# A change to a kernel

A Trainium2 kernel in raw Bass. Each change is traced through the code before it is run; then its result is given, and at the end why.

## The inputs

From the reference program:

~~~python
kernel_name = 'mk_flamingo_gated_d2_seqx_r4_7173f2'
~~~

The reference program's inputs, by name, type and shape:

~~~text
x: float32 [16, 128, 256]
ctx_1024: float32 [16, 128, 256]
mask_Bx1xS2_bk0: bool [16, 1, 128]
g_xattn: float32 [2]
g_ffn: float32 [2]
L0_ffn_Wg: float32 [256, 8]
L0_ffn_W_in: float32 [8, 256, 1024]
L0_ffn_W_out: float32 [8, 512, 256]
L1_xattn_Wq: float32 [256, 256]
L1_xattn_bq: float32 [256]
L1_xattn_Wk: float32 [256, 256]
L1_xattn_bk: float32 [256]
L1_xattn_Wv: float32 [256, 256]
L1_xattn_bv: float32 [256]
L1_ffn_gate_w: float32 [8, 256]
L1_ffn_w1: float32 [8, 256, 1024]
L1_ffn_w2: float32 [8, 1024, 256]
~~~

## The kernel

This version passes the check below. Parts that the changes do not touch are left out, as marked.

~~~python
import math
from contextlib import ExitStack
import numpy as np
import concourse.bass as bass
from concourse import mybir
ALU = mybir.AluOpType
ACT = mybir.ActivationFunctionType
AX = mybir.AxisListType
F32 = mybir.dt.float32
F32R = mybir.dt.float32r
BF16 = mybir.dt.bfloat16
F16 = mybir.dt.float16
# ... lines 13 to 15 left out
P = 128
NB, S, D = 16, 128, 256
T = NB * S
DC = D // P
E, K = 8, 2
QB = 4
NQ = NB // QB
QN = QB * P
NG = K * NB
F0 = 512
F1 = 1024
CAP = math.ceil(K * T / E * 1.25)
CT = CAP // P
TILES0 = E * CT
PAIRS = (CT + 1) // 2
WIDE1 = 2 * P
FULL1 = K * T // WIDE1
PAIRS1 = FULL1 + E - 1
NA = max(TILES0, 2 * PAIRS1)
SLOTS1 = 4
GROUPS = 4
HALF = CAP // 2
FB0 = F0 // P
FB1 = F1 // P
PIECES = 4
# ... lines 41 to 44 left out
WIN = DC * 2 * F0
WOUT0 = F0 // P * D
WOUT1 = F1 // P * D
# ... lines 48 to 54 left out
CF_W = _at
CB = {"before": (0, P), "ones": (P, 2 * P)}
# ... lines 57 to 63 stand in the diff
    def put(name, value):
        f[:, slice(*CF[name])] = value
    put("ident", np.eye(P))
# ... lines 67 to 80 left out
def build(nc, x, ctxt, mask, g_xattn, g_ffn, wg0, w_in, w_out, wq, bq, wk, bk, wvT, wv, bvc, bv, wg1T, w1, w2, cf_d, out):
    with ExitStack() as ctx:
        def sb(name, shape, dt=F32):
            return ctx.enter_context(nc.sbuf_tensor(name, shape, dt))
        def sem(name):
            return ctx.enter_context(nc.semaphore(name))
        xn_rows = [nc.dram_tensor(f"xn_rows{layer}", [T, width], F32) for layer, width in ((0, D), (1, DG))]
        y_rows = nc.dram_tensor("y_rows", [K * T + NA * P, D], F32)
        cf = sb("cf", [P, CF_W])
        cb = sb("cb", [P, CB_W], BF16)
        warm = sb("warm", [P, 2])
        number_table = sb("number_table", [P, P, PART], F16)
        slot16, low16, high16 = (sb(n, [P, NG], F16) for n in ("slot16", "low16", "high16"))
# ... lines 94 to 96 left out
        vv = sb("vv", [P, NB, D])
        xn = sb("xn", [P, 2, QB, D])
        xT = sb("xT", [P, DC, QN])
# ... lines 100 to 106 stand in the diff
        qT = flat(cx[:, 2 * QB:3 * QB, :]).rearrange("p (c n) -> p c n", c=DC)
# ... lines 108 to 114 stand in the diff
        bqbk = sb("bqbk", [P, DC])
        q_bias = sb("q_bias", [P, DC])
# ... lines 117 to 123 stand in the diff
        tg = sb("tg", [P, 4])
        tg2 = sb("tg2", [P, 1])
# ... lines 126 to 130 left out
        rstd = sb("rstd", [P, 1 + 3 * NQ, QB])
# ... lines 132 to 138 left out
        loc = sb("loc", [P, E, NG])
        sm = sb("sm", [P, 8, NG])
        smi = sb("smi", [P, 4, NG], I32)
        rr = sb("rr", [P, 4, NB])
# ... lines 143 to 153 stand in the diff
        row_o = sb("row_o", [P, NA], I32)
        gates = sb("gates", [P, NG])
        gate_rows = sb("gate_rows", [P, NB, K])
        second = sb("second", [P, NA])
        slot_gate = sb("slot_gate", [P, NA])
# ... lines 159 to 165 left out
        def context_at(q):
            return cT_all[:, :, q * QN:(q + 1) * QN]
# ... lines 168 to 176 left out
        PA, PB, PC, PD = psum("PA"), psum("PB"), psum("PC"), psum("PD")
# ... lines 178 to 180 left out
        wvg_psum = PA[:, 0, 0:(DC + 1) * E]
        def c(name):
            return cf[:, CF[name][0]:CF[name][1]]
        ident, decay = c("ident"), c("decay")
        before, ones_b = (cb[:, a:b] for a, b in (CB["before"], CB["ones"]))
# ... lines 186 to 191 left out
        def pair_at(x, pair):
            at = tiles_of(pair)
# ... lines 194 to 201 left out
        def yk(q, k):
            return ((ys[:, 0:QB, :], ys[:, QB:2 * QB, :]),
                    (xg[:, 2 * CT - QB:2 * CT, :], ring[:, 0:QB * D].rearrange("p (b d) -> p b d", b=QB)))[q % 2][k]
        cf_in, cb_ready, g_in, small_in, mask_in = (sem(n) for n in (
            "cf_in", "cb_ready", "g_in", "small_in", "mask_in"))
        wg_in, square0_ready, table_ready = sem("wg_in"), sem("square0_ready"), sem("table_ready")
        square1_ready, coef1_ready = sem("square1_ready"), sem("coef1_ready")
        xn1_ready = [sem(f"xn1_ready{q}") for q in range(NQ)]
        x_in = [sem(f"x_in{q}") for q in range(NQ)]
        ctx_in = [sem(f"ctx_in{q}") for q in range(NQ)]
# ... lines 212 to 221 stand in the diff
        coef_ready, xn0_ready, wide_ready, pad_ready = (sem(n) for n in (
# ... lines 223 to 225 left out
        xn_out0 = [sem("xn_out0a"), sem("xn_out0b")]
        xn_out1 = [sem("xn_out1a"), sem("xn_out1b")]
        chain = sem("dve_chain")
        e_arg, e_ready = sem("e_arg"), sem("e_ready")
        oh_ready, rank_done, map_ready, map_done = (sem(n) for n in ("oh_ready", "rank_done", "map_ready", "map_done"))
        oha_ready, slot_ready = sem("oha_ready"), sem("slot_ready")
        cum_ready, totals_done = sem("cum_ready"), sem("totals_done")
        rows_ready = sem("rows_ready")
        win_in, wout_in = [[sem(f"{n}{layer}") for layer in (0, 1)] for n in ("win_in", "wout_in")]
        win_hi, win_lo, wout_hi, wout_lo = [[sem(f"{n}{layer}") for layer in (0, 1)] for n in (
# ... lines 236 to 240 left out
        y0_done, y0_evac, ys0_free = sem("y0_done"), sem("y0_evac"), sem("ys0_free")
# ... lines 242 to 252 left out
        g1_in = [sem(f"g1_in{p}") for p in range(SLOTS1)]
# ... lines 254 to 276 stand in the diff
                if 0 <= q < NQ:
                    EV2[n, q] = len(EV2) + 1
        VAR, ROOT, COEF, XN = {}, {}, {}, {}
# ... lines 280 to 297 left out
        def piece_in(w, n):
            return w[:, 0:WIN].rearrange("p (k f) -> p k f", k=DC)[:, :, n * 2 * P:(n + 1) * 2 * P]
        def piece_out(w, n):
            return w[:, WIN + n * WOUT1 // PIECES:WIN + (n + 1) * WOUT1 // PIECES]
        def pair1(x, par):
            return flat(x[:, :, :])[:, par * DC * WIDE1:(par + 1) * DC * WIDE1]
# ... lines 304 to 310 stand in the diff
            return engine.value_load(first_i[0:1, 0:1], min_val=0, max_val=32)
        block = ctx.enter_context(nc.Block())
        @block.sync
        def _(sp):
            for q in range(NQ):
                sp.dma_start(xs[:, q * QB:(q + 1) * QB, :],
                             x[q * QB:(q + 1) * QB].rearrange("b p d -> p b d")).then_inc(x_in[q], 16)
# ... lines 318 to 331 stand in the diff
            sp.dma_start(wv_rows, wv.rearrange("(c p) d -> p c d", p=P)).then_inc(wv_in, 16)
            sp.dma_start(mask8[:, :], mask.rearrange("b o s -> (b o s)").partition_broadcast(P)).then_inc(mask_in, 16)
            def load(layer, wanted, first):
                src, n = ((w_in_v, w_out_v), (w1_v, w2_v))[layer][1 - first], (DC, (FB0, FB1)[layer])[1 - first]
                dst = raw[:, 0:WIN] if first else raw[:, WIN:WIN + (WOUT0, WOUT1)[layer]]
                sp.dma_start(dst.rearrange("p (c f) -> p c f", c=n), src[wanted])\
                    .then_inc((win_in if first else wout_in)[layer], 16)
            load(0, 0, False)
            sp.wait_ge(zero_ready, 1)
            for n in range(K * NQ):
                sp.dma_start(tiles(y_rows, n * QN, QB), ys[:, 0:QB, :]).then_inc(zero_out, 16)
            sp.wait_ge(ret_done, NQ)
            load(0, 0, True)
            for q in range(NQ):
                sp.wait_ge(xn1_ready[q], 1)
                sp.dma_start(tiles(xn_rows[0], q * QN, QB), xn[:, q % 2]).then_inc(xn_out0[q % 2], 16)
            sp.wait_ge(xt0_done, PAIRS)
            for e in range(1, E):
                for hi, lo, first in ((win_hi[0], win_lo[0], True), (wout_hi[0], wout_lo[0], False)):
                    sp.wait_ge(hi, 2 * e)
                    sp.wait_ge(lo, 2 * e)
                    load(0, e, first)
            def fetch(q):
                for k in range(K):
                    sp.dma_start(yk(q, k), tiles(y_rows, k * T + q * QN, QB)).then_inc(y_in[q], 16)
            for hi, lo, first in ((win_hi[0], win_lo[0], True), (wout_hi[0], wout_lo[0], False)):
                sp.wait_ge(hi, 2 * E)
                sp.wait_ge(lo, 2 * E)
# ... lines 360 to 386 left out
        def _(pool):
# ... lines 388 to 397 left out
            pool.tensor_copy(cb[:, :], cf[:, CF["before"][0]:CF["ones"][1]]).then_inc(cb_ready, 1)
            pool.wait_ge(small_in, 16 * 7)
            pool.tensor_tensor(bqbk[:, :], bqk[:, 0, :], bqk[:, 1, :], ALU.mult).then_inc(wide_ready, 1)
            for k in range(DC):
                pool.tensor_tensor(bv_wide[:, k, :], c("ones"), bqk[:, 2, k:k + 1].broadcast_to([P, P]),
                                   ALU.mult).then_inc(wide_ready, 1)
            for q in range(NQ):
                m = place(1, q)
# ... lines 406 to 419 stand in the diff
            def gather0(e, behind=None):
                for t in range(CT):
                    s = (e % 2) * CT + t
                    if behind is not None:
                        pool.wait_ge(hid0_done, behind * STEPS0 + t + 2)
                    pool.indirect_dma_start(xg[:, s, :], None, xn_rows[0].ap(), bass.IndirectOffsetOnAxis(
                        ap=row_x[:, e % E * CT + t:e % E * CT + t + 1], axis=0)).then_inc(g0_in[s], 16)
# ... lines 427 to 449 left out
            def share(q):
                pool.wait_ge(y_in[q], 32)
                n = q * QB + QB - 1
                rows = [yk(q, k)[:, QB - 1, :] for k in range(K)]
                for k in range(K):
                    ins = pool.tensor_tensor(rows[k], rows[k], gates[:, k * NB + n:k * NB + n + 1]
                                             .broadcast_to([P, D]), ALU.mult)
                for k in range(K):
                    ins.then_inc(pool_chain, 1)
                    pool.wait_ge(pool_chain, (q - 1) * K + k + 1)
# ... lines 460 to 466 stand in the diff
            early, last = slice(0, NB - QB), slice(NB - QB, NB)
# ... lines 468 to 471 left out
            for q in (NQ - 2, NQ - 1):
                m = place(3, q)
                pool.wait_ge(sd_ready, ROOT[3, q])
# ... lines 475 to 536 left out
        def _(act):
# ... lines 538 to 556 left out
            def context_out(q):
                act.wait_ge(evac_ready, EV1["cT", q])
                act.activation(context_at(q), turned_at(q)[:, :, :], ACT.Copy).then_inc(evac_done, 1)
            def sums_out():
                act.wait_ge(evac_ready, EV1["s", 0])
                act.activation(flat(wg_mean[:, :, :]), wg_sum, ACT.Copy, scale=-1.0 / D).then_inc(evac_done, 1)
            def weights_out():
                act.wait_ge(evac_ready, EV1["w", 0])
                for k in range(DC):
                    act.activation(wqkT[:, k, :], PC[:, 1 - k, 0:D], ACT.Copy)
                    act.activation(q_bias[:, k:k + 1], q_bias_psum[k], ACT.Copy)
                    act.activation(wg[:, 1, k, E:E + 1], key_bias_psum[k], ACT.Copy, scale=SCALE)
# ... lines 569 to 582 stand in the diff
                    ins = act.activation(junk1[:, b, :], xs[:, q * QB + b, :], ACT.Square,
                                         bias=lg[:, q * QB + b, E:E + 1], accum_out=mv[:, place(1, q), b, 1:2])
                ins.then_inc(square1_ready, 1)
# ... lines 586 to 606 left out
            root1(2)
# ... lines 608 to 615 stand in the diff
                act.activation(whi[:, k * 2 * F0:(k + 1) * 2 * F0], raw[:, k * 2 * F0:(k + 1) * 2 * F0], ACT.Copy)\
                    .then_inc(win_hi[0], 1)
            def wout0(e, k):
                act.wait_ge(wout_in[0], e * 16 + 16)
                act.activation(whi[:, wout_half(k)], raw[:, wout_half(k)], ACT.Copy).then_inc(wout_hi[0], 1)
            def xt0(e, pair):
                act.wait_ge(xt0_done, e * PAIRS + pair + 1)
                act.activation(pair_at(xhi, pair), bank0(pair), ACT.Copy).then_inc(xt0_hi, 1)
# ... lines 624 to 637 left out
            def evac0(par, e, tiles_now):
                for t in tiles_now:
                    act.wait_ge(y0_done, e * CT + t + 1)
                    act.wait_ge(ys0_free, e * CT + t + 1)
                    act.activation(ys[:, par * CT + t, :], PD[:, (par * CT + t) % 2, 0:D], ACT.Copy)\
                        .then_inc(y0_evac, 1)
# ... lines 644 to 659 left out
            act.sem_inc(y0_evac, 2)
# ... lines 661 to 665 left out
            with act.Fori(0, E // 2 - 1) as i:
                for par in (1, 0):
                    e = i * 2 + 2 - par
# ... lines 669 to 683 stand in the diff
            def queries_out(q):
                act.wait_ge(evac2_ready, EV2["qT", q])
                for k in range(DC):
                    ins = act.activation(qT[:, k, :], PB[:, k, :], ACT.Identity, bias=q_bias[:, k:k + 1])
                ins.then_inc(evac2_done, 1)
            def exponents(q):
                act.wait_ge(sc_ready, q + 1)
                for b in range(QB):
                    ins = act.activation(prb[:, b, :], scores_at(q)[:, b * S:(b + 1) * S], ACT.Exp,
                                         bias=att[:, q % 2, 1, b:b + 1], scale=SCALE,
                                         accum_out=att[:, q % 2, 2, b:b + 1])
                ins.then_inc(exp_done, 1)
            def shares_turned(q):
                act.wait_ge(evac2_ready, EV2["pT", q])
                act.activation(pT[:, :, :], PA[:, 1, :].rearrange("p (b s) -> p b s", b=QB), ACT.Copy)\
                    .then_inc(evac2_done, 1)
            def last_norm(q):
# ... lines 701 to 706 stand in the diff
                rows_turned(t)
# ... lines 708 to 827 left out
        def _(dve):
            links = [0]
            def link(ins):
                links[0] += 1
                ins.then_inc(chain, 1)
                dve.wait_ge(chain, links[0])
# ... lines 834 to 865 left out
            def retained(q):
# ... lines 867 to 871 left out
                dve.sem_inc(ret_used, 1)
            def added(q):
                xq = flat(xs[:, q * QB:(q + 1) * QB, :])
                link(dve.tensor_tensor(xq, xq, flat(xn0[q % 2]), ALU.add))
                dve.sem_inc(x1_ready, 1)
            def normalised1(q):
                m = place(1, q)
                dve.wait_ge(coef1_ready, q + 1)
                dve.wait_ge(xn_out0[q % 2], 16 * (q // 2))
                for b in range(QB):
                    ins = dve.tensor_scalar(xn[:, q % 2, b, :], xs[:, q * QB + b, :], rstd[:, m, b:b + 1],
                                            nmr[:, m, b:b + 1], ALU.mult, ALU.add)
                ins.then_inc(xn1_ready[q], 1)
            norm0(0)
            dve.wait_ge(ctx_in[0], 16)
            dve.tensor_tensor(cx2[:, 0], cx[:, 0:QB, :], cx[:, 0:QB, :], ALU.mult).then_inc(square0_ready, 1)
            coefs(0, 0)
# ... lines 889 to 893 left out
            dve.wait_ge(evac_done, EV1["s", 0])
# ... lines 895 to 938 left out
            def turned_slots(layer):
                dve.wait_ge(map_done, layer + 1)
                link(dve.tensor_copy(row_y[:, :], slot))
                link(dve.tensor_scalar(row_x[:, :], row_y[:, :], T - 1, None, ALU.bitwise_and))
# ... lines 943 to 962 stand in the diff
            dve.wait_ge(rank_done, 1)
            pick()
# ... lines 965 to 971 stand in the diff
            link(dve.tensor_tensor(lg[:, :, 0:E], lg[:, :, 0:E], top[:, :, 0:1].broadcast_to([P, NB, E]), ALU.subtract))
            of_token = root_of(1)
            link(dve.tensor_tensor(lg[:, :, 0:E], lg[:, :, 0:E], of_token.unsqueeze(2).broadcast_to([P, NB, E]), ALU.mult))
            link(dve.tensor_tensor(rr[:, 0, :], top[:, :, 1], top[:, :, 0], ALU.subtract))
            link(dve.tensor_tensor(rr[:, 0, :], rr[:, 0, :], of_token, ALU.mult))
            dve.sem_inc(e_arg, 1)
# ... lines 978 to 983 left out
            dve.sem_inc(target0_ready, 1)
# ... lines 985 to 1063 left out
            def split1(before_it, hi_done, done, piece, now=range(PIECES)):
                for n in now:
                    dve.wait_ge(hi_done, before_it + n + 1)
                    low(piece(wlo, n), piece(raw, n), piece(whi, n)).then_inc(done, 1)
            def combine(q):
                dve.wait_ge(y_in[q], 32)
                for k in range(K):
                    for b in range(QB - 1 if q else QB):
                        n = q * QB + b
                        ins = dve.scalar_tensor_tensor(xs[:, n, :], yk(q, k)[:, b, :],
                                                       gates[:, k * NB + n:k * NB + n + 1], xs[:, n, :],
                                                       ALU.mult, ALU.add)
                    link(ins)
                if q:
# ... lines 1078 to 1089 stand in the diff
                quad = slice(q * QB, (q + 1) * QB)
                link(dve.tensor_tensor(lg[:, quad, 0:E], logits[:, quad, 0:E],
                                       sd[:, place(2, q), :].unsqueeze(2).broadcast_to([P, QB, E]), ALU.mult))
                link(dve.tensor_tensor(part_lg[:, :, :], mixed[:, quad, :],
                                       att[:, q % 2, 3, :].unsqueeze(2).broadcast_to([P, QB, E]), ALU.mult))
                dve.sem_inc(lg_used, 1)
                link(dve.tensor_tensor(lg[:, quad, 0:E], lg[:, quad, 0:E], part_lg[:, :, :], ALU.add))
            def attended(q):
                dve.wait_ge(pv_done, q + 1)
                for b in range(QB):
                    xb = xs[:, q * QB + b, :]
                    n = q - NQ + 2
                    ins = dve.scalar_tensor_tensor(xb, PC[:, b // 2, (b % 2) * D:(b % 2 + 1) * D],
# ... lines 1103 to 1111 left out
            def highest(q):
# ... lines 1113 to 1117 left out
                dve.sem_inc(sc_ready, 1)
# ... lines 1119 to 1121 left out
                link(dve.tensor_scalar(att[:, q % 2, 3, :], att[:, q % 2, 3, :], tg[:, 1:2], None, ALU.mult))
            def joined(q):
# ... lines 1124 to 1140 stand in the diff
                highest(t)
# ... lines 1142 to 1223 left out
            def xt1(par, p):
                dve.wait_ge(xt1_hi, p + 1)
                low(pair1(xlo, par), PB[:, par, :], pair1(xhi, par)).then_inc(xt1_lo, 1)
            def evac1(par, p):
                dve.wait_ge(y1_done, p * GROUPS + GROUPS * 2)
                for t in range(2):
# ... lines 1230 to 1237 stand in the diff
            def step(par, p, more=2):
# ... lines 1239 to 1274 left out
        def _(pe):
# ... lines 1276 to 1280 left out
            def product(dst, lhs, rhs):
                for k, (a, b) in enumerate(zip(lhs, rhs)):
                    mm = pe.matmul(dst, a, b, start=(k == 0), stop=(k == len(lhs) - 1))
                return mm
# ... lines 1285 to 1298 left out
            def busy(count, at=PC[:, 0, 0:P]):
                for n in range(count):
                    pe.matmul(at, ident, decay, start=True, stop=True)
# ... lines 1302 to 1328 left out
            def value_weights():
                pe.wait_ge(wv_in, 16)
                pe.wait_ge(wg_ready, 1)
                for k in range(DC):
                    product(wvg_psum[:, k * E:(k + 1) * E], [wv_rows[:, m, k * P:(k + 1) * P] for m in range(DC)],
                            [wg[:, 1, m, 0:E] for m in range(DC)])
                pe.wait_ge(wide_ready, 1 + DC)
                product(wvg_psum[:, DC * E:(DC + 1) * E], [bv_wide[:, m, :] for m in range(DC)],
                        [wg[:, 1, m, 0:E] for m in range(DC)]).then_inc(evac_ready, 1)
            def context(q):
                pe.wait_ge(ctx_in[q], 16)
                if q >= 1:
                    pe.wait_ge(evac_done, EV1["cT", 0] if q == 1 else EV1["v", 1])
                else:
                    pe.wait_ge(evac_done, EV1["xT", NQ - 1])
                turn(cx[:, q * QB:(q + 1) * QB, :], turned_at(q)).then_inc(evac_ready, 1)
            def rows(q):
                pe.wait_ge(x1_ready, q + 1)
# ... lines 1347 to 1376 stand in the diff
            rows(0)
# ... lines 1378 to 1390 left out
            def ranks(layer):
                pe.wait_ge(oh_ready, layer + 1)
                pe.matmul(PD[:, 1, 0:E * NG], before, flat(oh[:, :, :]), start=True, stop=False)
                pe.wait_ge(cum_ready, layer + 1)
                pe.matmul(PD[:, 0, 288:288 + E], ones_b, cum[:, :, NG - 1], start=True, stop=True)\
                    .then_inc(totals_done, 1)
                pe.matmul(PD[:, 1, 0:E * NG], ones_b, flat(cum[:, :, :]), start=False, stop=True).then_inc(rank_done, 1)
# ... lines 1398 to 1405 stand in the diff
                mm.then_inc(map_done, 1)
            weights(0)
# ... lines 1408 to 1419 stand in the diff
                    for a, b in ((lhs_hi, rhs_hi), (lhs_hi, rhs_lo), (lhs_lo, rhs_hi)):
                        mm = pe.matmul(dst, a[k], b[k], start=(first and k == 0 and a is lhs_hi and b is rhs_hi),
                                       stop=(last and k == n - 1 and a is lhs_lo))
                return mm
            def xt0(i, par, e, pair, filler=0):
                if pair == 2:
                    pe.wait_ge(xt0_lo, e * PAIRS + 1)
                for t in tiles_of(pair):
                    s = par * CT + t
                    pe.wait_ge(g0_in[s], i * 16 + 16)
                    for k in range(DC):
                        mm = pe.transpose(bank0(pair)[:, t - tiles_of(pair)[0], k, :], xg[:, s, k * P:(k + 1) * P], ident)
# ... lines 1432 to 1465 left out
            def expert0(i, par, e):
# ... lines 1467 to 1481 left out
                xt0(i + par, 1 - par, e + 1, 1)
# ... lines 1483 to 1491 stand in the diff
                for par in range(2):
                    expert0(i, par, i * 2 + par)
# ... lines 1494 to 1509 stand in the diff
            def queries(t):
                pe.wait_ge(evac2_done, EV2["xT2", t])
                for m in range(DC):
                    mm = product(PB[:, m, :], [wqkT[:, k, m * P:(m + 1) * P] for k in range(DC)],
                                 [xT[:, k, :] for k in range(DC)])
                mm.then_inc(evac2_ready, 1)
            def shares_turned(q):
# ... lines 1517 to 1519 left out
                for b in range(QB):
                    mm = pe.transpose(PA[:, 1, b * S:(b + 1) * S], prb[:, b, :], ident)
# ... lines 1522 to 1529 stand in the diff
                pe.matmul(scores_at(t), ident16[:, :], mask_at[:, t * QN:(t + 1) * QN], start=True, stop=False)
                pe.wait_ge(evac2_done, EV2["qT", t])
                for b in range(QB):
                    for k in range(DC):
                        mm = pe.matmul(scores_at(t)[:, b * S:(b + 1) * S], qT[:, k, b * P:(b + 1) * P],
                                       cT[:, k, b * P:(b + 1) * P], start=False,
                                       stop=(b == QB - 1 and k == DC - 1))
                mm.then_inc(sc_done, 1)
            def mixed(q):
# ... lines 1539 to 1541 left out
                for b in range(QB):
                    n = NB * (E + 1) + (q * QB + b) * E
                    mm = pe.matmul(PD[:, 0, n:n + E], pT[:, b, :], vg[:, q * QB + b, :], start=True, stop=True)
                mm.then_inc(lg_done, 1)
            def attended(q):
# ... lines 1547 to 1553 stand in the diff
                mm.then_inc(pv_done, 1)
# ... lines 1555 to 1586 left out
            def hid1(par, p, g):
# ... lines 1588 to 1591 left out
                for n in range(2):
                    f = 2 * g + n
                    mm = exact(PA[:, g % 2, n * WIDE1:(n + 1) * WIDE1],
                               *([w[:, k * F1 + f * P:k * F1 + (f + 1) * P] for k in range(DC)] for w in (whi, wlo)),
                               *([pair1(v, par)[:, k * WIDE1:(k + 1) * WIDE1] for k in range(DC)] for v in (xhi, xlo)))
                mm.then_inc(hid1_done, 1)
            def out1(par, p, g):
                pe.wait_ge(h1_lo, p * GROUPS + g + 1)
                pe.wait_ge(wout_lo[1], (p + 1) * PIECES + g + 1)
# ... lines 1601 to 1610 stand in the diff
                out1(par, p, 0)
# ... lines 1612 to 1635 left out
def flat(ap):
    return ap.rearrange("p a b -> p (a b)")
# ... lines 1638 to 1665 left out
~~~

## The check

Each version is built for the chip and then run in the instruction-level simulator with its race detector on. The run must end, and the outputs must be finite and agree with the reference within bounds. A version can fail by a data race, a semaphore race, a deadlock, NaN or inf, wrong values, a read of memory that it has not written, or a refusal by the build. The simulator fills memory that was never written with NaN and refuses most reads of bytes that still belong to an earlier tile.

## Change 1, to the kernel above

~~~diff
--- before.py
+++ after.py
@@ -57,7 +57,8 @@
 CB_W = 2 * P
 MAP_PARTS = 4
 MAP_BLOCKS = 2
-PART = NG // MAP_PARTS
+PART = 2
+PAIRS_OF_GROUPS = NG // PART
 def constants():
     f = np.zeros((P, CF_W), np.float32)
     r = np.arange(P)
@@ -100,7 +101,8 @@
         h1 = flat(cT_all[:, :, :])[:, 0:GROUPS * 512]
         raw = sb("raw", [P, WIN + WOUT1])
         cx2 = raw[:, 0:2 * QB * D].rearrange("p (n b d) -> p n b d", n=2, b=QB)
-        whi, wlo = (sb(n, [P, WIN + WOUT1], F32R) for n in ("whi", "wlo"))
+        w_parts = sb("w_parts", [P, 2, WIN + WOUT1], F32R)
+        whi, wlo = (w_parts[:, n, :] for n in range(2))
         xhi, xlo = (sb(n, [P, DC, CAP], F32R) for n in ("xhi", "xlo"))
         hhi, hlo = (sb(n, [P, FB0 * CAP], F32R) for n in ("hhi", "hlo"))
         mask_at = flat(cx[:, 0:QB, :]).bitcast(BF16)
@@ -108,7 +110,8 @@
         xg = sb("xg", [P, 2 * CT, D])
         ys = sb("ys", [P, 2 * CT, D])
         mask8 = sb("mask8", [P, NB * S], U8)
-        wqkv = sb("wqkv", [P, 3, DC, D])
+        wqkv = sb("wqkv", [P, 2, DC, D])
+        wvx = sb("wvx", [P, DC, D + E])
         bqk = sb("bqk", [P, 3, DC])
         bvb = sb("bvb", [P, D])
         wg = sb("wg", [P, 2, DC, E + 1])
@@ -117,7 +120,7 @@
         row_term = sb("row_term", [P, 1])
         ident16 = sb("ident16", [P, P], BF16)
         wg_mean = sb("wg_mean", [P, 2, E])
-        wvg = sb("wvg", [P, DC + 1, E])
+        vg_bias = sb("vg_bias", [P, E])
         vg = sb("vg", [P, NB, E])
         part_lg = sb("part_lg", [P, QB, E])
         gts = sb("gts", [P, 4])
@@ -143,11 +146,11 @@
         xflat = flat(xg[:, :, :])
         xg1 = [xflat[:, n * DG:(n + 1) * DG] for n in range(SLOTS1)]
         rhs_a = xflat[:, 0:MAP_BLOCKS * NA * NG // 2].bitcast(F16)\
-            .rearrange("p (m a g) -> p m a g", m=MAP_PARTS, g=PART)
+            .rearrange("p (m a g) -> p m a g", m=PAIRS_OF_GROUPS, g=PART)
         by_slot, oha = (rhs_a[:, :, n * NA:(n + 1) * NA, :] for n in range(MAP_BLOCKS))
         ring = sb("ring", [P, NG * NA])
         ga = ring[:, 0:4 * HALF].rearrange("p (n c) -> p n c", n=4)
-        ohb = flat(ys[:, :, :])[:, 0:NG * P // 2].bitcast(F16).rearrange("p (m n g) -> p m n g", m=MAP_PARTS, n=P)
+        ohb = flat(ys[:, :, :])[:, 0:NG * P // 2].bitcast(F16).rearrange("p (m n g) -> p m n g", m=PAIRS_OF_GROUPS, n=P)
         inv = ring[:, 4 * HALF:4 * HALF + 4 * NA].rearrange("p (n a) -> p n a", a=NA)
         row_y = sb("row_y", [P, NA], I32)
         row_x = sb("row_x", [P, NA], I32)
@@ -212,10 +215,9 @@
         zero_ready, zero_out = sem("zero_ready"), sem("zero_out")
         sq_ready, ret_done, ret_used = sem("sq_ready"), sem("ret_done"), sem("ret_used")
         evac_ready, evac_done = sem("evac_ready"), sem("evac_done")
-        v_ready = sem("v_ready")
+        v_ready, values2_ready, last_values_out = (sem(n) for n in ("v_ready", "values2_ready", "last_values_out"))
         a_done, row_read = sem("a_done"), sem("row_read")
-        wv_in, wg_ready, x1_ready, vg_done, vg_ready = (sem(n) for n in (
-            "wv_in", "wg_ready", "x1_ready", "vg_done", "vg_ready"))
+        wv_in, wg_ready, x1_ready, vg_ready = (sem(n) for n in ("wv_in", "wg_ready", "x1_ready", "vg_ready"))
         var_ready, sd_ready = sem("var_ready"), sem("sd_ready")
         mean_ready, square_ready = sem("mean_ready"), sem("square_ready")
         ln_ready, root2_ready = sem("ln_ready"), sem("root2_ready")
@@ -254,23 +256,21 @@
         s1_out = [sem(f"s1_out{p}") for p in range(2)]
         xt1_done, xt1_hi, xt1_lo, hid1_done, silu_done = (sem(n) for n in (
             "xt1_done", "xt1_hi", "xt1_lo", "hid1_done", "silu_done"))
-        h1_hi, h1_lo, y1_done, y1_evac, ys1_free = (sem(n) for n in (
-            "h1_hi", "h1_lo", "y1_done", "y1_evac", "ys1_free"))
+        h1_hi, h1_lo, y1_done, y1_half, y1_evac, ys1_free = (sem(n) for n in (
+            "h1_hi", "h1_lo", "y1_done", "y1_half", "y1_evac", "ys1_free"))
         EV1 = {at: k + 1 for k, at in enumerate((
-            ("s", 0), ("xT", 0), ("xT", 1), ("xT", 2), ("xT", 3), ("w", 0), ("cT", 0), ("wv", 0), ("v", 0),
+            ("s", 0), ("xT", 0), ("xT", 1), ("xT", 2), ("xT", 3), ("w", 0), ("wv", 0), ("cT", 0), ("v", 0),
             ("cT", 1), ("v", 1), ("cT", 2), ("cT", 3), ("v", 2), ("v", 3)))}
         def retained_at(q):
             return (PA, PC)[q % 2]
-        def values_at(q):
-            return PB if q == 2 else PC
+        def value_banks(q):
+            return ((PA, PC), (PA, PC), (PC, PD), (PA, PB))[q]
         def turned_at(q):
             return PA if q == NQ - 1 else PB
         def rows_at(q):
             return context_at(NQ - 1) if q % 2 else xT[:, :, :]
         def logits_at(q):
             return PD[:, q % 2, 0:QB * (E + 1)]
-        def vg_at(q):
-            return (PA, PD)[q // 2][:, q % 2, 0:QB * E]
         EV2 = {}
         for t in range(NQ + 1):
             for n, q in (("xT2", t), ("qT", t), ("pT", t - 1)):
@@ -304,7 +304,7 @@
         def group1(x, g):
             return x[:, g * 512:(g + 1) * 512]
         def y1_at(par, t):
-            return (PC, PD)[par][:, t, 0:D]
+            return (PC, PD)[par][:, t, :]
         def number(engine):
             return engine.value_load(tabi[0:1, TAB_NUMBER, 0:1], min_val=FULL1, max_val=PAIRS1)
         def first_of(engine):
@@ -318,14 +318,16 @@
                 if q == 0:
                     sp.dma_start(gts[:, 0:2], g_xattn.partition_broadcast(P)).then_inc(g_in, 16)
                     sp.dma_start(gts[:, 2:4], g_ffn.partition_broadcast(P)).then_inc(g_in, 16)
-                    sp.dma_start(cf[:, :], cf_d).then_inc(cf_in, 16)
                 sp.dma_start(cx[:, q * QB:(q + 1) * QB, :],
                              ctxt[q * QB:(q + 1) * QB].rearrange("b p d -> p b d")).then_inc(ctx_in[q], 16)
+                if q == 0:
+                    sp.dma_start(cf[:, :], cf_d).then_inc(cf_in, 16)
                 if q == 1:
                     for n, w in enumerate((wg0, wg1T)):
                         sp.dma_start(wg[:, n, :, 0:E], w.rearrange("(c p) e -> p c e", p=P)).then_inc(wg_in, 16)
             for n, w in enumerate((wq, wk, wvT)):
-                sp.dma_start(wqkv[:, n, :, :], w.rearrange("(c p) d -> p c d", p=P)).then_inc(small_in, 16)
+                sp.dma_start(wqkv[:, n, :, :] if n < 2 else wvx[:, :, 0:D],
+                         w.rearrange("(c p) d -> p c d", p=P)).then_inc(small_in, 16)
             for n, b in enumerate((bq, bk, bvc)):
                 sp.dma_start(bqk[:, n, :], b).then_inc(small_in, 16)
             sp.dma_start(bvb[:, :], bv.partition_broadcast(P)).then_inc(small_in, 16)
@@ -406,14 +408,18 @@
                 pool.wait_ge(sd_ready, ROOT[1, q])
                 pool.tensor_tensor(nmr[:, m, :], lg[:, q * QB:(q + 1) * QB, E], rstd[:, m, :], ALU.mult)\
                     .then_inc(coef1_ready, 1)
-                if q < 2:
+                if q != 2:
                     pool.wait_ge(coef1_ready, q + 1)
+                    pool.wait_ge(xn_out0[q % 2], 16 * (q // 2))
                     for b in range(QB):
                         ins = pool.tensor_scalar(xn[:, q % 2, b, :], xs[:, q * QB + b, :], rstd[:, m, b:b + 1],
                                                  nmr[:, m, b:b + 1], ALU.mult, ALU.add)
                     ins.then_inc(xn1_ready[q], 1)
             def value_bias(n):
-                pool.wait_ge(evac_done, EV1["v", n // QB])
+                if n < 2 * QB:
+                    pool.wait_ge(evac_done, EV1["v", n // QB])
+                else:
+                    pool.wait_ge(last_values_out, 1)
                 ins = pool.tensor_tensor(vv[:, n, :], vv[:, n, :], bvb[:, :], ALU.add)
                 if n % QB == QB - 1:
                     ins.then_inc(v_ready, 1)
@@ -460,7 +466,10 @@
                     ins = pool.tensor_tensor(xs[:, n, :], xs[:, n, :], rows[k], ALU.add)
                 ins.then_inc(share_done, 1)
             pool.wait_ge(gates_ready, 1)
-            for q in range(1, NQ):
+            share(1)
+            for n in range(3 * QB, 4 * QB):
+                value_bias(n)
+            for q in range(2, NQ):
                 share(q)
             pool.drain()
             gate_step = (NQ - 1) * K + 1
@@ -569,14 +578,18 @@
                 act.activation(row_term[:, :], row_term_psum, ACT.Copy, scale=SCALE).then_inc(evac_done, 1)
             def values_out(q):
                 act.wait_ge(evac_ready, EV1["v", q])
-                act.activation(flat(vv[:, q * QB:(q + 1) * QB, :]), flat(values_at(q)[:, :, :]), ACT.Copy)\
-                    .then_inc(evac_done, 1)
+                for n in range(2):
+                    at = slice(q * QB + 2 * n, q * QB + 2 * n + 2)
+                    act.activation(vv[:, at, :], value_banks(q)[n][:, :, 0:D], ACT.Copy)
+                    ins = act.activation(vg[:, at, :], value_banks(q)[n][:, :, D:D + E], ACT.Copy)
+                ins.then_inc(evac_done, 1)
             def rows_out(q):
                 act.wait_ge(evac_ready, EV1["xT", q])
                 act.activation(rows_at(q), PB[:, :, :], ACT.Copy).then_inc(evac_done, 1)
             def value_weights_out():
                 act.wait_ge(evac_ready, EV1["wv", 0])
-                act.activation(flat(wvg[:, :, :]), wvg_psum, ACT.Copy).then_inc(evac_done, 1)
+                act.activation(wvx[:, :, D:D + E], wvg_psum[:, 0:DC * E].rearrange("p (c e) -> p c e", e=E), ACT.Copy)
+                act.activation(vg_bias[:, :], wvg_psum[:, DC * E:(DC + 1) * E], ACT.Copy).then_inc(evac_done, 1)
             def squares1(q):
                 act.wait_ge(lg_used, q + 1)
                 for b in range(QB):
@@ -608,8 +621,8 @@
             squares1(3)
             root1(3)
             weights_out()
+            value_weights_out()
             context_out(0)
-            value_weights_out()
             values_out(0)
             def win0(e, k):
                 act.wait_ge(win_in[0], e * 16 + 16)
@@ -669,15 +682,17 @@
                     hid0(e)
                     out0(par, e)
             hid0(E - 1)
-            evac0(1, E - 1, range(CT))
-            context_out(2)
-            context_out(3)
-            act.preload_act_table_set("natural_log_exp_and_others")
             def split1(arrived, count, done, piece, now=range(PIECES)):
                 act.wait_ge(arrived, count)
                 for n in now:
                     act.activation(piece(whi, n), piece(raw, n), ACT.Copy).then_inc(done, 1)
-            split1(win_in[1], 16, win_hi[1], piece_in)
+            for t in range(CT):
+                evac0(1, E - 1, [t])
+                if t < PIECES:
+                    split1(win_in[1], 16, win_hi[1], piece_in, (t,))
+            context_out(2)
+            context_out(3)
+            act.preload_act_table_set("natural_log_exp_and_others")
             def rows_turned(q):
                 act.wait_ge(evac2_ready, EV2["xT2", q])
                 act.activation(xT[:, :, :], PB[:, :, :], ACT.Copy).then_inc(evac2_done, 1)
@@ -701,6 +716,12 @@
                 if q >= 2:
                     act.wait_ge(xn_out1[xn3(q)], 16)
                 normalise(3, q, xn[:, xn3(q)])
+            def last_values(q):
+                act.wait_ge(evac_ready, EV1["v", q])
+                for n in range(2):
+                    ins = act.activation(vv[:, q * QB + 2 * n:q * QB + 2 * n + 2, :], value_banks(q)[n][:, :, 0:D], ACT.Copy)
+                ins.then_inc(last_values_out, 1)
+            last_values(NQ - 1)
             root(2, 0)
             normalise(2, 0, xn[:, 0])
             for t in range(NQ - 1):
@@ -943,20 +964,32 @@
                 dve.sem_inc(rows_ready, 1)
             slot, real = (PD[:, 0, 128 + n * NA:128 + (n + 1) * NA] for n in range(MAP_BLOCKS))
             def maps(layer):
-                def over_parts(x):
-                    return x[:, :].rearrange("p (m g) -> p m g", g=PART).unsqueeze(2).broadcast_to([P, MAP_PARTS, NA, PART])
-                dve.tensor_tensor(oha, over_parts(high16), number_table[:, 0:NA, :].unsqueeze(1)
-                                  .broadcast_to([P, MAP_PARTS, NA, PART]), ALU.is_equal).then_inc(oha_ready, 1)
+                def over_pairs(x, m, n):
+                    return x[:, m.start * PART:m.stop * PART].rearrange("p (m g) -> p m g", g=PART).unsqueeze(2)\
+                        .broadcast_to([P, m.stop - m.start, n, PART])
+                every = slice(0, PAIRS_OF_GROUPS)
+                dve.tensor_tensor(oha, over_pairs(high16, every, NA), number_table[:, 0:NA, :].unsqueeze(1)
+                                  .broadcast_to([P, PAIRS_OF_GROUPS, NA, PART]), ALU.is_equal).then_inc(oha_ready, 1)
                 dve.wait_ge(oha_ready, layer + 1)
-                dve.tensor_tensor(by_slot, oha, over_parts(slot16), ALU.mult).then_inc(slot_ready, 1)
+                dve.tensor_tensor(by_slot, oha, over_pairs(slot16, every, NA), ALU.mult).then_inc(slot_ready, 1)
                 for n in range(MAP_PARTS):
-                    dve.tensor_tensor(ohb[:, n, :, :], low16[:, n * PART:(n + 1) * PART].unsqueeze(1)
-                                      .broadcast_to([P, P, PART]), number_table[:, :, :], ALU.is_equal)\
+                    m = slice(n * PAIRS_OF_GROUPS // MAP_PARTS, (n + 1) * PAIRS_OF_GROUPS // MAP_PARTS)
+                    dve.tensor_tensor(ohb[:, m, :, :], over_pairs(low16, m, P), number_table[:, :, :].unsqueeze(1)
+                                      .broadcast_to([P, m.stop - m.start, P, PART]), ALU.is_equal)\
                         .then_inc(map_ready, 1)
             def value_gates(q):
-                dve.wait_ge(vg_done, q + 1)
-                link(dve.tensor_tensor(vg[:, q * QB:(q + 1) * QB, :], vg_at(q).rearrange("p (b e) -> p b e", e=E),
-                                       wvg[:, DC:DC + 1, :].broadcast_to([P, QB, E]), ALU.add))
+                dve.wait_ge(evac_done, EV1["v", q])
+                link(dve.tensor_tensor(vg[:, q * QB:(q + 1) * QB, :], vg[:, q * QB:(q + 1) * QB, :],
+                                       vg_bias[:, :].unsqueeze(1).broadcast_to([P, QB, E]), ALU.add))
+                dve.sem_inc(vg_ready, 1)
+            def wide_gates(q):
+                dve.wait_ge(evac_ready, EV1["v", q])
+                if q == NQ - 1:
+                    dve.wait_ge(last_values_out, 1)
+                for n in range(2):
+                    ins = dve.tensor_tensor(vg[:, q * QB + 2 * n:q * QB + 2 * n + 2, :], value_banks(q)[n][:, :, D:D + E],
+                                            vg_bias[:, :].unsqueeze(1).broadcast_to([P, 2, E]), ALU.add)
+                link(ins)
                 dve.sem_inc(vg_ready, 1)
             one_hots(0)
             normalised1(2)
@@ -965,7 +998,6 @@
             link(dve.tensor_scalar(sm[:, 1, :], smi[:, 0, :], float(CAP), float(64), ALU.is_ge, ALU.mult))
             link(dve.scalar_tensor_tensor(sm[:, 2, :], eidx[:, :], float(CT), smi[:, 2, :], ALU.mult, ALU.add))
             link(dve.tensor_tensor(high16[:, :], sm[:, 1, :], sm[:, 2, :], ALU.add))
-            normalised1(3)
             dve.wait_ge(zero_out, 16 * K * NQ)
             dve.wait_ge(table_ready, 1)
             maps(0)
@@ -1078,12 +1110,12 @@
                     dve.wait_ge(share_done, q)
             masks()
             split1(0, win_hi[1], win_lo[1], piece_in)
-            value_gates(2)
+            wide_gates(2)
             def values_joined(q):
-                dve.wait_ge(evac_ready, EV1["v", q])
-                dve.tensor_tensor(vv[:, q * QB:(q + 1) * QB, :],
-                                  flat(values_at(q)[:, :, :]).rearrange("p (b d) -> p b d", b=QB),
-                                  bvb[:, :].unsqueeze(1).broadcast_to([P, QB, D]), ALU.add).then_inc(v_ready, 1)
+                for n in range(2):
+                    ins = dve.tensor_tensor(vv[:, q * QB + 2 * n:q * QB + 2 * n + 2, :], value_banks(q)[n][:, :, 0:D],
+                                            bvb[:, :].unsqueeze(1).broadcast_to([P, 2, D]), ALU.add)
+                ins.then_inc(values2_ready, 1)
             def mixed_logits(q):
                 dve.wait_ge(lg_done, NQ + q + 1)
                 dve.wait_ge(root2_ready, q + 1)
@@ -1124,17 +1156,15 @@
                 combine(q)
                 dve.sem_inc(yk_used, 1)
                 norm_stats(2, q)
+            values_joined(2)
             joined(0)
-            value_gates(3)
-            values_joined(2)
+            wide_gates(3)
             coefs(2, 0)
             for t in range(NQ - 1):
                 joined(t + 1)
                 if t >= 2:
                     attended(t - 2)
                 coefs(2, t + 1)
-                if t == 0:
-                    values_joined(3)
                 row_terms(t)
                 if t >= 2:
                     norm_stats(3, t - 2)
@@ -1230,8 +1260,14 @@
                     j = p * 2 + t
                     dve.wait_ge(ys1_free, j + 1)
                     dve.wait_ge(slot_gate_ready, j + 1)
-                    dve.tensor_scalar(ys[:, par * 2 + t, :], y1_at(par, t), slot_gate[:, bass.ds(j, 1)], None,
-                                      ALU.mult).then_inc(y1_evac, 1)
+                    dve.tensor_scalar(ys[:, par * 2 + t, :], y1_at(par, t)[:, 0:D], slot_gate[:, bass.ds(j, 1)], None,
+                                      ALU.mult).then_inc(y1_half, 1)
+                for t in range(2):
+                    j = p * 2 + t
+                    dve.wait_ge(y1_half, j + 1)
+                    dve.scalar_tensor_tensor(ys[:, par * 2 + t, :], y1_at(par, t)[:, D:2 * D],
+                                             slot_gate[:, bass.ds(j, 1)], ys[:, par * 2 + t, :], ALU.mult,
+                                             ALU.add).then_inc(y1_evac, 1)
             def group(p, g):
                 dve.wait_ge(h1_hi, p * GROUPS + g + 1)
                 low(group1(hlo, g), group1(h1, g), group1(hhi, g)).then_inc(h1_lo, 1)
@@ -1347,30 +1383,19 @@
                 if q >= 1:
                     pe.wait_ge(evac_done, EV1["xT", q - 1])
                 turn(xs[:, q * QB:(q + 1) * QB, :]).then_inc(evac_ready, 1)
-            def values(q):
-                pe.wait_ge(evac_done, max(EV1["cT", q], EV1["w", 0]) if q == 0 else max(EV1["cT", q], EV1["v", 0]))
+            def wide_values(q):
+                pe.wait_ge(evac_done, max(EV1["cT", q], EV1["v", 0]) if q == 1 else EV1["cT", q])
                 cT = context_at(q)
                 for b in range(QB):
-                    mm = product(values_at(q)[:, b // 2, (b % 2) * D:(b % 2 + 1) * D],
-                                 [cT[:, k, b * P:(b + 1) * P] for k in range(DC)],
-                                 [wqkv[:, 2, k, :] for k in range(DC)])
+                    mm = product(value_banks(q)[b // 2][:, b % 2, 0:D + E],
+                                 [cT[:, k, b * P:(b + 1) * P] for k in range(DC)], [wvx[:, k, :] for k in range(DC)])
                 mm.then_inc(evac_ready, 1)
             def rows_router(q):
                 pe.wait_ge(evac_done, EV1["xT", q])
                 if q >= 2:
                     pe.wait_ge(lg_used, q - 1)
                 router(0, q)
-            def value_gates(q, tiles_now=range(QB)):
-                pe.wait_ge(evac_done, max(EV1["cT", q], EV1["wv", 0]))
-                if q >= 2:
-                    pe.wait_ge(y0_evac, 2 + E * CT)
-                cT = context_at(q)
-                for b in tiles_now:
-                    mm = product(vg_at(q)[:, b * E:(b + 1) * E], [cT[:, k, b * P:(b + 1) * P] for k in range(DC)],
-                                 [wvg[:, k, :] for k in range(DC)])
-                if QB - 1 in tiles_now:
-                    mm.then_inc(vg_done, 1)
-            busy(8, early_fill)
+            busy(2, early_fill)
             retention(0)
             router_sums()
             retention(1)
@@ -1398,8 +1423,8 @@
             def invert(layer):
                 pe.wait_ge(slot_ready, layer + 1)
                 for g in range(NG):
-                    if g % PART == 0:
-                        pe.wait_ge(map_ready, layer * MAP_PARTS + g // PART + 1)
+                    if g % (NG // MAP_PARTS) == 0:
+                        pe.wait_ge(map_ready, layer * MAP_PARTS + g // (NG // MAP_PARTS) + 1)
                     mm = pe.matmul(PD[:, 0, 128:128 + MAP_BLOCKS * NA],
                                    ohb[:, g // PART, :, g % PART], rhs_a[:, g // PART, :, g % PART],
                                    start=(g == 0), stop=(g == NG - 1))
@@ -1408,12 +1433,12 @@
             pe.wait_ge(cb_ready, 1)
             ranks(0)
             weights(1)
+            value_weights()
             context(0)
-            value_weights()
-            value_gates(0)
-            values(0)
+            wide_values(0)
             invert(0)
             context(1)
+            wide_values(1)
             def exact(dst, lhs_hi, lhs_lo, rhs_hi, rhs_lo, first=True, last=True):
                 n = len(lhs_hi)
                 for k in range(n):
@@ -1483,9 +1508,7 @@
                 output(range(1, CT))
             pe.wait_ge(evac_done, EV1["cT", 1])
             xt0(0, 0, 0, 0, filler=1)
-            value_gates(1)
             xt0(0, 0, 0, 1, filler=1)
-            values(1)
             pe.wait_ge(evac_done, EV1["v", 1])
             pe.wait_ge(target0_ready, 1)
             with pe.Fori(0, E // 2) as i:
@@ -1494,16 +1517,18 @@
             pe.wait_ge(hid0_used, E * STEPS0 + 2)
             context(2)
             context(3)
-            value_gates(2)
-            value_gates(3)
-            values(2)
-            values(3)
-            for n in range(16):
-                pe.matmul(PA[:, 0, 0:P], ident, decay, start=True, stop=True)
+            pe.wait_ge(y0_evac, 2 + E * CT)
+            wide_values(2)
+            wide_values(3)
+            pe.wait_ge(values2_ready, 1)
+            pe.wait_ge(vg_ready, 3)
+            for n in range(32):
+                pe.matmul(PC[:, 0, 0:P], ident, decay, start=True, stop=True)
             def rows_turned(t):
                 pe.wait_ge(xn_ready, XN[2, t])
                 if t == 0:
-                    pe.wait_ge(v_ready, NQ - 1)
+                    pe.wait_ge(last_values_out, 1)
+                    pe.wait_ge(vg_ready, NQ)
                 else:
                     pe.wait_ge(evac2_done, EV2["qT", t - 1])
                 turn(xn[:, 0]).then_inc(evac2_ready, 1)
@@ -1522,8 +1547,6 @@
                 mm.then_inc(evac2_ready, 1)
             def scores(t):
                 pe.wait_ge(pad_ready, 2)
-                if t == 1:
-                    pe.wait_ge(vg_ready, NQ)
                 if t >= 2:
                     pe.wait_ge(exp_done, t - 1)
                 cT = context_at(t)
@@ -1547,7 +1570,7 @@
                 if q >= 1:
                     pe.wait_ge(pv_used, q)
                 else:
-                    pe.wait_ge(v_ready, NQ)
+                    pe.wait_ge(v_ready, NQ - 1)
                 for b in range(QB):
                     mm = pe.matmul(PC[:, b // 2, (b % 2) * D:(b % 2 + 1) * D], pT[:, b, :], vv[:, q * QB + b, :],
                                    start=True, stop=True)
@@ -1601,10 +1624,13 @@
                 if g == 0:
                     pe.wait_ge(y1_evac, p * 2 + 2)
                 for t in range(2):
-                    at = [g * 512 + n * WIDE1 + t * P for n in range(2)]
-                    mm = exact(y1_at(par, t), *([h[:, a:a + P] for a in at] for h in (hhi, hlo)),
-                               *([w[:, WIN + (2 * g + n) * D:WIN + (2 * g + n + 1) * D] for n in range(2)]
-                                 for w in (whi, wlo)), first=g == 0, last=g == GROUPS - 1)
+                    for n in range(2):
+                        a = g * 512 + n * WIDE1 + t * P
+                        at = slice(WIN + (2 * g + n) * D, WIN + (2 * g + n + 1) * D)
+                        pe.matmul(y1_at(par, t), hhi[:, a:a + P], w_parts[:, :, at], start=(g == 0 and n == 0),
+                                  stop=False)
+                        mm = pe.matmul(y1_at(par, t)[:, 0:D], hlo[:, a:a + P], whi[:, at], start=False,
+                                       stop=(g == GROUPS - 1 and n == 1))
                 mm.then_inc(y1_done, 1)
             def step(i, par, p, more=2):
                 hid1(par, p, 2)
~~~

### Trace

1. Hunks in order.
 - PART 8→2, and PAIRS_OF_GROUPS = 16.
 - whi and wlo become views of `w_parts`.
 - wqkv loses its third block to `wvx` [P,2,264]; `wvg` becomes `vg_bias`.
 - `rhs_a` and `ohb` take m=16, g=2.
 - Semaphores values2_ready, last_values_out and y1_half are new; vg_done goes.
 - EV1 puts ("wv",0) before ("cT",0); `value_banks` replaces values_at and vg_at; y1_at widens to 512 columns.
 - SP moves the cf load and sends the wvT load to `wvx`.
 - Pool normalises q=3, and value_bias covers rows 12..15 after share(1).
 - ACT: values_out, value_weights_out, split1 between evac0 tiles, last_values.
 - DVE: maps, value_gates, wide_gates, values_joined, evac1.
 - PE: wide_values, the order of calls, invert's waits, waits in rows_turned, scores and attended, out1.

2. Maps. CAP=640, CT=5, NA=46, NG=32. `over_pairs(high16, every, NA)` is [P,16,46,2], and so are the table view and `oha`. Part n covers m 4n..4n+3, which is groups 8n..8n+7. In invert, g=0 waits layer*4+1, g=8 waits +2 and g=24 waits +4; each matmul reads `[:, g // 2, :, g % 2]`. These match. The ohb write has three free dimensions, the count that the oha write already had. Sizes of rhs_a and ohb do not change. The fill of `number_table` is left out; its shape is still [P,P,PART].

3. Space. wvx adds 528 floats against 512 removed; wvg 24 becomes 8: net zero. number_table shrinks from 2048 to 512 bytes. No growth.

4. EV1 counts. s=1, xT=2..5, w=6, wv=7, cT0=8, v0=9, cT1=10, v1=11, cT2=12, cT3=13, v2=14, v3=15. The printed PE order is value_weights, context(0), wide_values(0), invert, context(1), wide_values(1), later context(2), context(3), wide_values(2), wide_values(3). ACT prints weights_out, value_weights_out, context_out(0), values_out(0). Each number meets its own producer. evac_done stops at 13; does anything wait for 14 or 15 on it? value_bias for n≥8 uses last_values_out and wide_gates uses evac_ready, so nothing printed does.

5. wide_values(0) writes PA and PC, 264 columns in each of four separate banks, so each start flag clears its own bank. PA bank 0 held wvg_psum; the wait for cT0=8 covers wv=7, and with it the ACT write of `wvx[:, :, D:D + E]`. PC's weights are covered by 6. wide_values(1) waits 10, past v0=9. The retention banks were read before x1_ready, which PE has already met in rows().

6. After wide_values(1), PE runs `xt0(0, 0, 0, 0, filler=1)` and pair 1 before the wait for v1=11. Can these touch PA or PC while ACT's values_out(1) reads them? The printed transposes go to bank0(pair), not to a value bank by any printed line. What `filler` does is left out; `busy` has the default `at=PC[:, 0, 0:P]`, so a filler with that default would overwrite tile b=2. The printed lines do not show such a call, and the point stays open as the chief risk.

7. Pool xn1. q=3: slot 1, `pool.wait_ge(xn_out0[q % 2], 16)`, satisfied after SP stores q=1. DVE keeps q=2 in slot 0 and waits for coef1_ready 3. SP stores 0,1,2,3 in order. No cycle.

8. ACT's early split. whi's input part still serves expert 7's hidden matmuls on PE; may ACT overwrite it between evac tiles? `hid0(E - 1)` stands before, so ACT has taken all of that expert's hidden steps, which come from those matmuls. out0 reads only columns from WIN on. DVE's reads of raw and whi end before `sp.wait_ge(lo, 2 * E)`, which precedes the reload behind win_in[1]. Can the split hang with tile 4 not yet evacuated? The SP waits printed ahead are win_hi[0] and win_lo[0]; the load line itself is left out. No printed dependence on tile 4 exists.

9. Late values. PE waits y0_evac 42 = 2+40, freeing PD; hid0_used precedes. q=2 goes to PC/PD, q=3 to PA/PB after 13, so both turned banks are out. DVE alone reads PC/PD: wide_gates(2) after evac_ready 14, then values_joined(2). PE waits values2_ready 1 and vg_ready 3 before the 32 fillers on PC. PA/PB are read by ACT in last_values, then by DVE after `dve.wait_ge(last_values_out, 1)`, so the two engines do not meet in a bank. rows_turned(0) waits last_values_out and vg_ready 4 before writing PB.

10. Is there a cycle? Pool's rows 12..15 wait for ACT's last_values, which needs PE's wide_values(3), which needs evac_done 13 and y0_evac 42. None needs Pool's share(2) or DVE's combine(2). DVE's combine may then wait for share_done. wide_gates(3) precedes coefs(2,0), and PE reaches rows_turned after it. No loop.

11. v_ready now counts Pool's quads 0, 1 and 3, three in all. `pe.wait_ge(v_ready, NQ - 1)` asks for 3, and quad 2 is covered by values2_ready. The vg wait removed from scores moved earlier, to rows_turned(0).

12. out1. hhi times [whi|wlo] fills 512 columns, one bank, starting at g=0, n=0. hlo·whi adds to columns 0:256. The sum of halves is the three former products. No matmul that writes columns 256:512 carries stop; scores likewise leaves regions without one, and the Trainium skill's PSUM page gives last_mm no observable effect on hardware. The moving operand has two free dimensions, 2×256, within the 512 limit of the skill's TensorE page. wlo is covered by `wout_lo[1]`, and lo follows hi.

13. evac1. p=0 raises y1_half to 1, 2 and waits 1, 2; p=1 waits 3, 4; p=22 waits 45, 46. So the in-place read of ys follows its write with a wait on the same engine. y1_evac still rises twice a pair, only after the second half, so PE overwrites a bank only after both halves are read, and the stores see complete rows. Each instruction has one PSUM tensor input.

14. Weighing. No printed line gives a certain fault. The riskiest new access is the wide value result in PA/PC, with transposes and fillers issued before v1. The printed wait for `EV1["v", 1]` closes it against the expert loop; the filler's bank is not shown. If it were PC, a data race would come first. The forecast is a pass.

Verdict before the run: it passes the check (chance of passing: 74 in 100).

### Result

The version failed with a data race.

~~~text
RaceCondition: Single-core race (core 0)
READ(rstd) without proper synchronization with prior op WRITE(rstd) which is Activation instruction #54, but this READ is only synchronized with Activation instructions through #48.
Prior Instruction I-1555 : ACT Activation wait:S[ln_ready]>=8 out=[dt.float32@rstd_set+16:[[52, 128], [1, 4]]] in=[dt.float32@lnv_set+16:[[52, 128], [1, 4]], 0, -0.5, 0] func=ActivationFunctionType.Exp  update:S[sd_ready]++1
Current Instruction I-3079 : DVE TensorTensor wait:S[dve_chain]>=44 out=[dt.float32@lg_set:[[144, 128], [9, 16], [1, 8]]] in=[dt.float32@lg_set:[[144, 128], [9, 16], [1, 8]], dt.float32@rstd_set+4:[[52, 128], [1, 16], [0, 8]]] op=AluOpType.mult  update:S[dve_chain]++1
~~~

## Trying a fix

The DVE multiply I-3079 reads 16 floats of rstd from offset 4, all four layer-1 quads. ACT's Exp I-1555, instruction #54, writes the last four, from offset 16, likely place(1, 3), and raises sd_ready; DVE is ordered only through ACT #48. The read is the multiply by `of_token`. Pool waits for ROOT[1, 3] on sd_ready before raising coef1_ready to 4. DVE used to inherit that order from the wait in `normalised1(3)`; deleting that call on DVE left it only `normalised1(2)`, with a wait for 3. Step 7 checked only xn. A repair must order DVE behind the fourth root. Waiting for coef1_ready NQ just before the read does so and leaves the normalisation on Pool. The second product with `of_token` follows the same wait.

~~~diff
--- before.py
+++ after.py
@@ -1004,4 +1004,5 @@
             link(dve.tensor_tensor(lg[:, :, 0:E], lg[:, :, 0:E], top[:, :, 0:1].broadcast_to([P, NB, E]), ALU.subtract))
             of_token = root_of(1)
+            dve.wait_ge(coef1_ready, NQ)
             link(dve.tensor_tensor(lg[:, :, 0:E], lg[:, :, 0:E], of_token.unsqueeze(2).broadcast_to([P, NB, E]), ALU.mult))
             link(dve.tensor_tensor(rr[:, 0, :], top[:, :, 1], top[:, :, 0], ALU.subtract))
~~~

Pool raises coef1_ready to 4 only after its own wait on the fourth root, so DVE's wait for NQ = 4 orders both products with `of_token` behind I-1555. No cycle should arise: DVE waited for the same count earlier in its stream before the change, and Pool raises it ahead of its xn_out0 wait. What remains is a second fault behind the first, in the late value banks, the filler's bank or the split accumulation of `out1`; the trace found none there. Chance of passing: 77 in 100.

The patched version passed the check.

The run confirms that DVE lacked an order behind ACT's fourth root and that the check finds no second fault behind it; the patched version was not run on a chip. The lines that define `place`, `root_of` and `ROOT` are left out, so that the count `ROOT[1, 3]` includes I-1555 is borne out by the run and not by the print. The wait cures the fault. It also puts DVE behind Pool's `nmr` product for quad 3, slightly more than the read needs; a wait on `sd_ready` for `ROOT[1, NQ - 1]` would be narrower. Nothing of the change is undone, and `maps(0)` still runs ahead of the wait.

## Why change 1 failed

By the Trainium skill's architecture overview, engines run in parallel and are ordered only by semaphores. Before the change the wait inside DVE's own `normalised1(3)` protected the later reads of the roots, although it was written for the normalisation. Neither `zero_out` nor `table_ready`, waited on afterwards, is tied by a printed line to that write.

A chip would be exposed too, since DVE could read stale roots. How often timing would hide it was not measured.

The trace in hindsight. Step 7 went wrong by omission. It says "DVE keeps q=2 in slot 0 and waits for coef1_ready 3" and checks the new Pool writer and the slot, but never asks what the deleted call had guaranteed to later DVE lines. Step 1 also leaves that deletion out of its DVE line.

The reader stands a few lines below the deletion: `of_token` holds one root for each of the NB=16 tiles and is broadcast over the E columns, so quad 3's roots are needed there.

Step 14's forecast of a pass is therefore false, and its "No printed line gives a certain fault" overlooks this pair, although the body of `root_of` is left out and the print alone does not make the fault certain. Its named danger, the filler of step 6, produced no reported fault, and the patched version keeps those calls.

To carry over. When work moves from one engine to another, list the waits that leave with it and check every later read or write, on the old engine or on one ordered through it, that relied on them indirectly, including accesses to buffers the moved call only read.
